# A change to a kernel

A Trainium2 kernel in Tile for eight cores. Each change is traced through the code before it is run; then its result is given, and at the end why.

## The inputs

From the reference program:

~~~python
kernel_name = 'mk_macaron_d1_jaxref_r4_38c966'
~~~

The reference program's inputs, by name, type and shape, before any split over the cores:

~~~text
L0_attn_x: bfloat16 [4, 512, 512]
L0_attn_w_in: bfloat16 [2560, 512]
L0_attn_w_out: bfloat16 [512, 512]
L0_ffn_switch_w: bfloat16 [8, 262144]
L0_ffn_switch_b: bfloat16 [8]
L0_ffn_w1: bfloat16 [8, 32, 32]
L0_ffn_b1: bfloat16 [8, 32]
L0_ffn_w2: bfloat16 [8, 32, 32]
L0_ffn_b2: bfloat16 [8, 32]
L0_ffn_w3: bfloat16 [512, 512]
L0_ffn_b3: bfloat16 [512]
~~~

## The kernel

This version passes the check below.

~~~python
import ml_dtypes
import numpy as np
import concourse.bass as bass
from concourse import mybir
from concourse.libnrt import (
    TRN2_NUM_CORES_PER_NODE as NODE,
    PhysicalAddress,
    get_dma_mask_from_physical,
    logical_to_physical_core_id,
)
BF = mybir.dt.bfloat16
F32 = mybir.dt.float32
U32 = mybir.dt.uint32
I32 = mybir.dt.int32
OP = mybir.AluOpType
AF = mybir.ActivationFunctionType
AX = mybir.AxisListType
GROUPS = [list(range(8))]
LN_EPS = 1e-5
RMS_EPS = 1.1920928955078125e-07
def input_shard_spec():
    return {}
def _constants():
    p = np.arange(128)
    ident = np.eye(128)
    same = (p[:, None] % 32 == p[None, :] % 32)
    spread = np.stack([same & (p[:, None] // 32 == c) for c in range(4)], 1).astype(np.float32)
    diag = (p[:, None] % 32 == np.arange(32)[None, :]).astype(np.float32)
    heads = np.zeros((128, 4, 16))
    for j in range(4):
        heads[p, j, 4 * j + p // 32] = 1.0
    cb = np.concatenate(
        [ident, 2 * ident, diag, heads.reshape(128, 64), spread.reshape(128, 512)], 1
    ).astype(ml_dtypes.bfloat16)
    headsT = heads.transpose(2, 1, 0).reshape(16, 512).astype(ml_dtypes.bfloat16)
    batch = (p[:, None] // 32 == np.arange(4)[None, :]).astype(np.float32)
    odd = np.broadcast_to(np.array([[0.0, 1.0]]), (128, 2))
    cf = np.concatenate([ident, batch, odd], 1).astype(np.float32)
    return cb, headsT, cf
def kernel(tc, ins, outs):
    ET = mybir.EngineType
    with tc.manual_schedule(engines={ET.PE, ET.DVE, ET.Activation, ET.SP, ET.Pool}):
        _body(tc, ins, outs)
def _body(tc, ins, outs):
    ET = mybir.EngineType
    nc = tc.nc
    x = ins["L0_attn_x"]
    w_in, w_out = ins["L0_attn_w_in"], ins["L0_attn_w_out"]
    sw, sb = ins["L0_ffn_switch_w"], ins["L0_ffn_switch_b"]
    w1, b1 = ins["L0_ffn_w1"], ins["L0_ffn_b1"]
    w2, b2 = ins["L0_ffn_w2"], ins["L0_ffn_b2"]
    w3, b3 = ins["L0_ffn_w3"], ins["L0_ffn_b3"]
    out = outs[0]
    cb_np, headsT_np, cf_np = _constants()
    cb_d = nc.inline_tensor(cb_np, name="c_bf")
    headsT_d = nc.inline_tensor(headsT_np, name="c_headsT")
    cf_d = nc.inline_tensor(cf_np, name="c_f32")
    with tc.sbuf_pool(name="c", bufs=1) as cp, tc.sbuf_pool(name="w", bufs=2) as wp, tc.psum_pool(
        name="ps", bufs=4
    ) as pp, tc.psum_pool(name="acc", bufs=3) as ap_, tc.psum_pool(name="dm", bufs=1) as dp:
        def ps(dt=F32, shape=(128, 512)):
            return pp.tile(list(shape), dt, name="ps", tag="ps")
        def acc():
            return ap_.tile([128, 512], F32, name="acc", tag="acc")
        zb = cp.tile([128, 512], BF, name="zb")
        nc.vector.memset(zb[:], 0.0)
        dum = dp.tile([128, 512], F32, name="dum")
        def keep_warm(n):
            for _ in range(n):
                nc.tensor.matmul(dum[:], zb[:, 0:128], zb[:], start=True, stop=True)
        mhalf = cp.tile([128, 8], F32, name="mhalf")
        nc.gpsimd.memset(mhalf[:], -0.5)
        econst = cp.tile([128, 8], F32, name="econst")
        nc.gpsimd.memset(econst[:], float(np.e))
        warm = cp.tile([128, 1], F32, name="warm")
        nc.gpsimd.tensor_tensor(warm[:], econst[:, 0:1], mhalf[:, 0:1], OP.pow)
        sw3 = sw[:, :].rearrange("e (s d) -> s e d", d=512)
        xs = [cp.tile([128, 2, 256], BF, name="xs%d" % g) for g in range(2)]
        ws = cp.tile([128, 8, 256], BF, name="ws")
        cf = cp.tile([128, 134], F32, name="cf")
        xr = cp.tile([128, 2, 512], BF, name="xr")
        W = cp.tile([128, 2, 8, 512], BF, name="W")
        def after(i, what):
            tc.add_manual_dep(
                i.ins, what.ins.name, mybir.DependencyInfo(mybir.DependencyClass.Sync, mybir.DependencyReason.DATA),
                reason="loads start behind an exchange")
        x_rows = x[:, :, :].rearrange("b s d -> (b s) d")
        for arm in tc.SwitchCoreId([ET.SP, ET.Activation], n=NODE):
            r = arm.logical % 8
            for g, eng in enumerate((nc.sync, nc.scalar)):
                eng.dma_start(
                    out=xs[g][:],
                    in_=x[2 * g : 2 * g + 2, r * 64 : r * 64 + 64, :].rearrange("b s (h d) -> (s h) b d", h=2))
            nc.sync.dma_start(out=cf[:], in_=cf_d[:, :])
            for h, eng in enumerate((nc.sync, nc.scalar)):
                eng.dma_start(
                    out=ws[:, 4 * h : 4 * h + 4],
                    in_=sw3[r * 64 : r * 64 + 64, 4 * h : 4 * h + 4, :].rearrange("s e (h d) -> (s h) e d", h=2))
            nc.sync.dma_start(out=xr[:], in_=x_rows[r * 256 : r * 256 + 256, :].rearrange("(t p) d -> p t d", p=128))
        nc.scalar.preload_act_table(AF.Sqrt)
        half_sp = nc.sync.partition_id() % 2
        pid = nc.vector.partition_id()
        slot = (pid // 2) * 2
        half = pid % 2
        wn = cp.tile([128, 2, 2, 32], BF, name="wn")
        nc.gpsimd.dma_start(out=wn[:, 0], in_=w1[:, :, :].rearrange("(c e) f d -> (e f) c d", c=2))
        nc.gpsimd.dma_start(out=wn[:, 1], in_=w2[:, :, :].rearrange("(c e) f d -> (e f) c d", c=2))
        rows = cp.tile([1, 2568], BF, name="rows")
        for w, b in enumerate((b1, b2)):
            nc.gpsimd.dma_start(
                out=rows[:, w * 1024 : w * 1024 + 1024].rearrange("o (e h f) -> o e h f", e=8, h=4),
                in_=b[None, :, None, :].broadcast_to([1, 8, 4, 32]))
        C = cp.tile([128, 864], BF, name="C")
        nc.gpsimd.dma_start(out=C[:], in_=cb_d[:, :])
        nc.gpsimd.dma_start(out=rows[:, 2048:2560], in_=b3[None, :])
        nc.gpsimd.dma_start(out=rows[:, 2560:2568], in_=sb[None, :])
        headsT = cp.tile([16, 4, 128], BF, name="headsT")
        nc.gpsimd.dma_start(out=headsT[:].rearrange("p a b -> p (a b)"), in_=headsT_d[:, :])
        b3row, sbrow = rows[:, 2048:2560], rows[:, 2560:2568]
        idents = cp.tile([128, 2, 128], F32, name="idents")
        for i, f in enumerate((0.5, 2.0)):
            nc.gpsimd.tensor_scalar(idents[:, i], cf[:, 0:128], f, None, OP.mult)
        identh, identd = idents[:, 0], idents[:, 1]
        identb = cp.tile([128, 128], BF, name="identb")
        nc.gpsimd.tensor_scalar(identb[:], cf[:, 0:128], 0.5, None, OP.mult)
        ident, ident2, DG = C[:, 0:128], C[:, 128:256], C[:, 256:288]
        HEADS = C[:, 288:352].rearrange("p (j h) -> p j h", j=4)
        SPREAD = C[:, 352:864].rearrange("p (e m) -> p e m", e=4)
        W1all = cp.tile([128, 8, 4, 32], BF, name="W1all")
        nc.vector.memset(W1all[:], 0.0)
        W2all = cp.tile([128, 8, 32], BF, name="W2all")
        ball = cp.tile([128, 2, 8], F32, name="ball")
        epst = cp.tile([128, 1], F32, name="epst")
        nc.vector.memset(epst[:], LN_EPS)
        ones1 = cp.tile([1, 128], BF, name="ones1")
        nc.vector.memset(ones1[:], 1.0)
        ones2 = cp.tile([128, 128], BF, name="ones2")
        nc.gpsimd.memset(ones2[:], 1.0)
        onesf = cp.tile([128, 128], F32, name="onesf")
        nc.vector.memset(onesf[:], 1.0)
        every = [cp.tile([128, 8, 512], BF, name="every%d" % t) for t in range(2)]
        def diag_logits(pst, nm):
            msk = wp.tile([128, 8, 32], F32, name="msk" + nm)
            nc.vector.tensor_tensor(
                msk[:], pst.rearrange("p (e m) -> p e m", e=8), DG[:, None, :].broadcast_to([128, 8, 32]), OP.mult)
            part = wp.tile([128, 8], F32, name="part" + nm)
            nc.vector.reduce_sum(part[:], msk[:], AX.X)
            return part
        class Exchange:
            def __init__(self, dst):
                self.dst = dst
                self.cm = tc.collective(replica_groups=GROUPS, shared_outs=[dst], sems=1)
                self.cc = self.cm.__enter__()
            def send(self, src):
                (recv,) = self.cc.sems
                inc = self.cc.remote_dma_broadcast_einops(self.dst, src, remote_sem=recv, repeat="R p f -> S p R f")
                self.cc.wait_inc(recv, inc, acquire=[self.dst])
                self.cm.__exit__(None, None, None)
        def transpose_token_tile(src, dst, t, ev):
            pt = ps(BF, (128, 4, 128))
            for j in range(4):
                nc.tensor.transpose(pt[:, j, :], src[:, j * 128 : (j + 1) * 128], ident)
            ev(dst[:, t], pt[:])
        def layernorms(srcs, dst, keep, st, nm, fill, then):
            mv = wp.tile([128, 2, 2], F32, name="mv" + nm)
            rs = wp.tile([128, 2], F32, name="rs" + nm)
            for t in range(2):
                w = 512 // len(srcs[t])
                for i, src in enumerate(srcs[t]):
                    nc.vector.bn_stats(st[:, t, 6 * i : 6 * i + 6], src[:, 0:w])
                    nc.scalar.copy(keep[:, t, w * i : w * i + w], src[:, 0:w])
                nc.vector.bn_aggr(mv[:, t, :], st[:, t, :])
                nc.gpsimd.tensor_tensor(rs[:, t : t + 1], mv[:, t, 1:2], mhalf[:, 0:1], OP.pow)
            fill()
            for t in range(2):
                nc.vector.tensor_scalar(dst[:, t], keep[:, t], mv[:, t, 0:1], rs[:, t : t + 1], OP.subtract, OP.mult)
                then(t)
        RW = cp.tile([128, 2, 64], BF, name="RW")
        exs = [cp.tile([128, 8], F32, name="ex%d" % i) for i in range(2)]
        never = "max_index over 8 values"
        def ffn(L, xT, fin_acc, nm, ex, early, cut, w3s=None):
            top = wp.tile([128, 8], F32, name="top" + nm)
            idx = wp.tile([128, 8], U32, name="idx" + nm)
            nc.vector.max(top[:], L[:])
            nc.vector.max_index(idx[:], top[:], L[:])
            dl = wp.tile([128, 7], F32, name="dl" + nm)
            nc.vector.tensor_scalar(dl[:], top[:, 1:8], top[:, 0:1], None, OP.subtract)
            nc.gpsimd.tensor_tensor(ex[:, 1:8], econst[:, 1:8], dl[:], OP.pow)
            early()
            def expert(k, engines):
                return nc.values_load(
                    idx[0:1, k : k + 1], engines=engines, min_val=0, max_val=7, skip_runtime_bounds_check_because=never)
            H = wp.tile([128, 2, 2, 512], BF, name="H" + nm)
            z = wp.tile([128, 2, 512], BF, name="z" + nm)
            W2 = wp.tile([128, 2, 32], BF, name="W2" + nm)
            ei, ev = [], [expert(k, [ET.DVE]) for k in range(2)]
            for t in range(2):
                for k in range(2):
                    hp = ps()
                    if t == 0:
                        ei.append(expert(k, [ET.PE, ET.Activation]))
                    nc.tensor.matmul(
                        hp[:], W1all[:, bass.ds(ei[k], 1)].rearrange("p o h f -> p (o h f)"),
                        xT[:, t].rearrange("p j m -> p (j m)"), start=True, stop=True)
                    nc.scalar.activation(H[:, t, k], hp[:], AF.Gelu, bias=ball[:, 0, bass.ds(ei[k], 1)])
            w2 = [W2all[:, bass.ds(e, 1), :].rearrange("p o d -> p (o d)") for e in ev]
            nc.vector.tensor_copy(W2[:, 0], w2[0])
            nc.vector.tensor_scalar(W2[:, 1], w2[1], ex[:, 1:2], None, OP.mult)
            sm = wp.tile([128, 1], F32, name="sm" + nm)
            nc.vector.reduce_sum(sm[:], ex[:], AX.X)
            b2s = wp.tile([128, 1], F32, name="b2s" + nm)
            nc.vector.scalar_tensor_tensor(
                b2s[:], ball[:, 1, bass.ds(ev[1], 1)], ex[:, 1:2], ball[:, 1, bass.ds(ev[0], 1)], OP.mult, OP.add)
            rsm = wp.tile([128, 1], F32, name="rsm" + nm)
            nc.vector.reciprocal(rsm[:], sm[:])
            b2g = wp.tile([128, 1], F32, name="b2g" + nm)
            nc.vector.tensor_tensor(b2g[:], b2s[:], rsm[:], OP.mult)
            xb = wp.tile([128, 2, 512], BF, name="xb" + nm)
            b2b = wp.tile([128, 128], BF, name="b2b" + nm)
            if w3s is not None:
                nc.vector.tensor_scalar(b2b[:], ones2[:], b2g[:], None, OP.mult)
            o = [None, None]
            def experts_out(t, k):
                if k == 0:
                    o[t] = ps()
                for h in range(4):
                    g = slice(32 * h, 32 * h + 32)
                    nc.tensor.matmul(
                        o[t][g, :], W2[g, k], H[g, t, k], start=(k == 0), stop=(k == 1), tile_position=(32 * h, 32 * h))
            def residual(t):
                add = xT[:, t].rearrange("p j m -> p (j m)")
                if w3s is None:
                    nc.vector.tensor_scalar(xb[:, t], add, b2g[:], None, OP.add)
                    add = xb[:, t]
                for q in range(2):
                    m = slice(256 * q, 256 * q + 256)
                    nc.vector.scalar_tensor_tensor(z[:, t, m], o[t][:, m], rsm[:], add[:, m], OP.mult, OP.add)
            def bias2(t, lo, hi):
                nc.tensor.matmul(fin_acc[t, lo][:, 0 : hi - lo], b2b[:], w3s[:, lo:hi], start=False, stop=False)
            def project(t, lo, hi):
                for j in range(4):
                    nc.tensor.matmul(
                        fin_acc[t, lo][:, 0 : hi - lo], z[:, t, j * 128 : (j + 1) * 128], w3T[:, j, lo:hi],
                        start=False, stop=(j == 3))
            if w3s is None:
                for t in range(2):
                    for k in range(2):
                        experts_out(t, k)
                    residual(t)
                for c in cut:
                    project(*c)
            else:
                for k in range(2):
                    experts_out(0, k)
                residual(0)
                experts_out(1, 0)
                for c in cut[:2]:
                    bias2(*c)
                for c in cut[:2]:
                    project(*c)
                experts_out(1, 1)
                residual(1)
                for c in cut[2:]:
                    bias2(*c)
                for c in cut[2:]:
                    project(*c)
        ev1 = cp.tile([128, 8, 8], F32, name="ev1")
        ex1 = Exchange(ev1[:])
        keep_warm(14)
        st2 = cp.tile([128, 4, 2, 6], F32, name="st2")
        mvs = cp.tile([128, 4, 2], F32, name="mvs")
        sds = cp.tile([128, 4], F32, name="sds")
        rss = cp.tile([128, 4], F32, name="rss")
        nbs = cp.tile([128, 1], F32, name="nbs")
        xsn = cp.tile([128, 4, 256], BF, name="xsn")
        P = [slice(0, 2), slice(2, 4)]
        def half_stats(b):
            nc.vector.bn_stats(st2[:, b, 0, :], xs[b // 2][:, b % 2, :])
        def other_half(g):
            nc.vector.stream_shuffle(st2[:, P[g], 1, :], st2[:, P[g], 0, :], [p ^ 1 for p in range(32)])
        def deviations(g):
            for b in range(4)[P[g]]:
                nc.vector.bn_aggr(mvs[:, b, :], st2[:, b].rearrange("p h s -> p (h s)"))
            nc.scalar.activation(sds[:, P[g]], mvs[:, P[g], 1], AF.Sqrt, bias=epst[:])
        def inverse(g):
            nc.vector.reciprocal(rss[:, P[g]], sds[:, P[g]])
        def normalise_batch(b):
            nc.vector.tensor_scalar(xsn[:, b, :], xs[b // 2][:, b % 2, :], mvs[:, b, 0:1], rss[:, b : b + 1], OP.subtract, OP.mult)
        for b in range(3):
            half_stats(b)
        other_half(0)
        half_stats(3)
        deviations(0)
        other_half(1)
        deviations(1)
        inverse(0)
        BSEL = cp.tile([128, 128], F32, name="BSEL")
        nc.vector.tensor_scalar(BSEL[:], onesf[:], cf[:, bass.ds(128 + pid // 2, 1)], None, OP.mult)
        nbs_i = nc.vector.scalar_tensor_tensor(nbs[:], mvs[:, 1, 0:1], -1.0, rss[:, 1:2], OP.mult, OP.mult)
        after(nc.sync.dma_start(out=W[:, 0, 0:4], in_=sw3[bass.ds(half_sp * 256, 128), 0:4, :]), nbs_i)
        nc.scalar.activation(xsn[:, 1, :], xs[0][:, 1, :], AF.Identity, bias=nbs[:], scale=rss[:, 1:2])
        normalise_batch(0)
        inverse(1)
        nc.vector.transpose(out=RW[:, 0, 0:32], in_=wn[:, 0, 0, :])
        for b in (2, 3):
            normalise_batch(b)
        nc.vector.transpose(out=RW[:, 0, 32:64], in_=wn[:, 1, 0, :])
        nc.vector.transpose(out=RW[:, 1, 0:32], in_=wn[:, 0, 1, :])
        nc.vector.transpose(out=RW[:, 1, 32:64], in_=wn[:, 1, 1, :])
        lps = ps()
        for dc in range(8):
            for b in range(4):
                nc.tensor.matmul(
                    lps[32 * b : 32 * b + 32, 0:256], xsn[:, b, dc * 32 : dc * 32 + 32], ws[:, :, dc * 32 : dc * 32 + 32],
                    start=(dc == 0), stop=(dc == 7), tile_position=(0, 32 * b))
        wps = ps(F32, (128, 8, 64))
        for e in range(8):
            nc.tensor.matmul(wps[:, e], SPREAD[:, e % 4], RW[:, e // 4, :], start=True, stop=True)
        for h in range(4):
            nc.scalar.copy(W1all[32 * h : 32 * h + 32, :, h, :], wps[32 * h : 32 * h + 32, :, 0:32])
        nc.scalar.copy(W2all[:], wps[:, :, 32:64])
        bps = ps()
        for e in range(16):
            nc.tensor.matmul(bps[:, e : e + 1], rows[:, e * 128 : e * 128 + 128], ones1[:, 0:1], start=True, stop=True)
        cut1 = [(0, 0, 512), (1, 0, 256), (1, 256, 512)]
        a1 = {}
        for t, lo, hi in cut1:
            a1[t, lo] = acc()
            nc.tensor.matmul(a1[t, lo][:, 0 : hi - lo], ident2, xr[:, t, lo:hi], start=True, stop=False)
            nc.tensor.matmul(a1[t, lo][:, 0 : hi - lo], ones1[:], b3row[:, lo:hi], start=False, stop=False)
        sto = cp.tile([128, 2, 6], F32, name="sto")
        mvo = cp.tile([128, 2, 2], F32, name="mvo")
        nc.vector.bn_stats(sto[:, 0, :], xr[:, 0, :])
        part1 = diag_logits(lps[:, 0:256], "1")
        ex1.send(part1[:])
        sbpad = cp.tile([1, 8, 8], BF, name="sbpad")
        nc.gpsimd.memset(sbpad[:], 0.0)
        for r in range(0, 8, 2):
            nc.gpsimd.tensor_copy(sbpad[:, r, :], sbrow)
        dz = cp.tile([128, 4, 256], F32, name="dz")
        nc.gpsimd.memset(dz[:], 0.0)
        Tt = cp.tile([128, 4, 4], F32, name="Tt")
        nc.gpsimd.memset(Tt[:], 1e-6)
        tt = cp.tile([128, 4, 3], F32, name="tt")
        two = cp.tile([128, 1], F32, name="two")
        nc.gpsimd.memset(two[:], 2.0)
        for e in exs:
            nc.gpsimd.memset(e[:, 0:1], 1.0)
        lst = [cp.tile([128, 2, 18], F32, name="lst%d" % i) for i in range(2)]
        for i, e in enumerate((4 * LN_EPS, LN_EPS)):
            nc.gpsimd.memset(lst[i][:], 0.0)
            nc.gpsimd.memset(lst[i][:, :, 14:15], 512 * e)
        nc.vector.bn_stats(sto[:, 1, :], xr[:, 1, :])
        for t in range(2):
            nc.vector.bn_aggr(mvo[:, t, :], sto[:, t, :])
        nc.vector.tensor_copy(ball[:], bps[:, 0:16].rearrange("p (w e) -> p w e", w=2))
        sdo = cp.tile([128, 2], F32, name="sdo")
        nc.scalar.activation(sdo[:], mvo[:, :, 1], AF.Sqrt, bias=epst[:])
        rso = cp.tile([128, 2], F32, name="rso")
        nc.vector.reciprocal(rso[:], sdo[:])
        xn = cp.tile([128, 2, 512], BF, name="xn")
        xT = cp.tile([128, 2, 4, 128], BF, name="xTa")
        nc.scalar.preload_act_table_set("gelu_and_others")
        def normalise(t):
            nc.vector.tensor_scalar(xn[:, t], xr[:, t], mvo[:, t, 0:1], rso[:, t : t + 1], OP.subtract, OP.mult)
        normalise(0)
        normalise(1)
        l1 = ps()
        nc.tensor.matmul(l1[:, 64:72], ones1[:], sbrow, start=True, stop=True)
        nc.tensor.matmul(l1[:, 0:64], BSEL[:], ev1[:].rearrange("p r e -> p (r e)"), start=True, stop=True)
        xT_ev = []
        for t in range(2):
            transpose_token_tile(xn[:, t], xT, t, lambda o, i: xT_ev.append((o, i)))
        nc.scalar.copy(*xT_ev[0])
        keep_warm(2)
        L1 = wp.tile([128, 8], F32, name="L1")
        e1_done = nc.vector.reduce_sum(L1[:], l1[:, 0:72].rearrange("p (r e) -> p e r", e=8), AX.X)
        w3T = cp.tile([128, 4, 512], BF, name="w3T")
        after(nc.sync.dma_start_transpose(out=w3T[:], in_=w3[:, :]), e1_done)
        winT = cp.tile([128, 5, 4, 512], BF, name="winT")
        for n in (3, 1, 2, 0, 4):
            after(nc.sync.dma_start_transpose(out=winT[:, n], in_=w_in[n * 512 : (n + 1) * 512, :]), e1_done)
        woT = cp.tile([128, 4, 512], BF, name="woT")
        after(nc.sync.dma_start_transpose(out=woT[:], in_=w_out[:, :]), e1_done)
        for e in range(4, 16, 2):
            nc.sync.dma_start(
                out=W[:, e // 8, e % 8 : e % 8 + 2], in_=sw3[bass.ds(half_sp * 256 + e // 8 * 128, 128), e % 8 : e % 8 + 2, :])
        x1T_ev = []
        ffn(L1, xT, a1, "1", exs[0], lambda: nc.vector.tensor_copy(*xT_ev[1]), cut1)
        nc.scalar.preload_act_table_set("sigmoid_and_others")
        xn2 = cp.tile([128, 2, 512], BF, name="xn2")
        x2T = cp.tile([128, 2, 4, 128], BF, name="x2T")
        x1 = cp.tile([128, 2, 512], F32, name="x1")
        a2 = {}
        def inject2(lo, hi):
            nc.tensor.matmul(a2[0, 0][:, lo:hi], identh, x1[:, 0, lo:hi], start=(lo == 0), stop=False)
        def inject2_first():
            keep_warm(2)
            a2[0, 0] = acc()
            inject2(0, 256)
            inject2(256, 384)
        def normalised2(t):
            transpose_token_tile(xn2[:, t], x2T, t, nc.vector.tensor_copy if t else nc.scalar.copy)
            if t == 0:
                inject2(384, 512)
        layernorms(
            [[a1[0, 0]], [a1[1, 0], a1[1, 256]]], xn2, x1, lst[0], "b", inject2_first, normalised2)
        xh = cp.tile([128, 2, 512], BF, name="xh")
        nc.gpsimd.tensor_copy(xh[:, 0], x1[:, 1])
        nc.gpsimd.tensor_tensor(xh[:, 1], x1[:, 1], xh[:, 0], OP.subtract)
        w3p = cp.tile([128, 2, 512], F32, name="w3p")
        w3s = cp.tile([128, 512], BF, name="w3s")
        for i in range(2):
            nc.gpsimd.tensor_tensor(w3p[:, i], w3T[:, 2 * i], w3T[:, 2 * i + 1], OP.add)
        nc.gpsimd.tensor_tensor(w3s[:], w3p[:, 0], w3p[:, 1], OP.add)
        def pair(n, h):
            b = ps(F32, (128, 2, 256))
            for jj in range(2):
                j = 2 * h + jj
                for d in range(4):
                    nc.tensor.matmul(
                        b[:, jj], winT[:, n, d, j * 128 : (j + 1) * 128], x2T[:, :, d, :], start=(d == 0), stop=(d == 3))
            return b
        def big(dt, nm):
            return cp.tile([128, 4, 256], dt, name=nm)
        aa = big(F32, "aa")
        kk, vv, kv = big(BF, "kk"), big(BF, "vv"), big(BF, "kv")
        qq, sq, gt, ng = big(BF, "qq"), big(BF, "sq"), big(BF, "gt"), big(BF, "ng")
        Pc, Pf, uu, hh = big(BF, "Pc"), big(BF, "Pf"), big(BF, "uu"), big(BF, "hh")
        gq, vg, yy = big(BF, "gq"), big(BF, "vg"), big(BF, "yy")
        S = [slice(0, 2), slice(2, 4)]
        fl = "p j m -> p (j m)"
        ch = "p j (c s) -> p (j c) s"
        evc = cp.tile([128, 8, 4], F32, name="evc")
        ms = cp.tile([128, 32], F32, name="ms")
        yb = cp.tile([128, 32], F32, name="yb")
        ybu = cp.tile([128, 32], I32, name="ybu")
        t2 = cp.tile([128, 32], F32, name="t2")
        rib = cp.tile([128, 2, 16], BF, name="rib")
        ssp = ps()
        def rsqrt_pieces():
            yield nc.vector.tensor_scalar(ms[:], ssp[:, 0:32], 1.0 / 32, RMS_EPS, OP.mult, OP.add)
            yield nc.vector.tensor_scalar(ybu[:], ms[:].bitcast(I32), 1, None, OP.logical_shift_right)
            yield nc.vector.tensor_scalar(yb[:].bitcast(I32), ybu[:], -1.0, float(0x5F3759DF), OP.mult, OP.add)
            for it in range(2):
                yield nc.vector.tensor_tensor(t2[:], yb[:], yb[:], OP.mult)
                yield nc.vector.scalar_tensor_tensor(t2[:], t2[:], -0.5, ms[:], OP.mult, OP.mult)
                dst = yb[:] if it < 1 else rib[:].rearrange("p t h -> p (t h)")
                yield nc.vector.scalar_tensor_tensor(dst, t2[:], 1.5, yb[:], OP.add, OP.mult)
        rsq = rsqrt_pieces()
        def p_a(h):
            pa = pair(3, h)
            nc.scalar.activation(aa[:, S[h]], pa[:], AF.Sigmoid, bias=two[:])
        def p_a_first():
            pa = [ps(F32, (128, 256)) for _ in range(2)]
            for t in range(2):
                for j in range(2):
                    for d in range(4):
                        nc.tensor.matmul(
                            pa[j][:, t * 128 : t * 128 + 128], winT[:, 3, d, j * 128 : (j + 1) * 128], x2T[:, t, d, :],
                            start=(d == 0), stop=(d == 3))
            for j in range(2):
                nc.scalar.activation(aa[:, j], pa[j][:], AF.Sigmoid, bias=two[:])
        def prefix(sl):
            nc.vector.tensor_scalar(aa[:, sl], aa[:, sl], 0.6, 0.9995, OP.max, OP.min)
            nc.vector.tensor_scalar(
                dz[:, sl].rearrange(ch, c=4)[:, :, 0], aa[:, sl].rearrange(ch, c=4)[:, :, 0], 1e6, None, OP.mult)
            nc.vector.tensor_tensor_scan(
                Pc[:, sl].rearrange(fl), aa[:, sl].rearrange(fl), dz[:, sl].rearrange(fl), 0.0, OP.mult, OP.max)
        def full_prefix(h):
            tot = Pc[:, S[h]].rearrange("p j (c s) -> p j c s", c=4)[:, :, 0:3, 63]
            nc.gpsimd.tensor_scalar(tt[:, S[h]], tot, 1e-6, None, OP.mult)
            for c in range(3):
                nc.gpsimd.tensor_tensor(Tt[:, S[h], c + 1], Tt[:, S[h], c], tt[:, S[h], c], OP.mult)
            nc.gpsimd.tensor_tensor(
                Pf[:, S[h]].rearrange("p j (c s) -> p j c s", c=4), Pc[:, S[h]].rearrange("p j (c s) -> p j c s", c=4),
                Tt[:, S[h], :, None].broadcast_to([128, 2, 4, 64]), OP.mult)
        def head_sums():
            for t in range(2):
                for j in range(4):
                    nc.tensor.matmul(
                        ssp[:, t * 16 : t * 16 + 16], sq[:, j, t * 128 : (t + 1) * 128], HEADS[:, j, :],
                        start=(j == 0), stop=(j == 3))
        def p_kv(h):
            pk = pair(1, h)
            nc.scalar.activation(kk[:, S[h]], pk[:], AF.Tanh)
            pv = pair(2, h)
            nc.scalar.copy(vv[:, S[h]], pv[:])
        def p_q(h):
            pq = pair(0, h)
            nc.scalar.activation(sq[:, S[h]], pq[:], AF.Square)
            nc.scalar.copy(qq[:, S[h]], pq[:])
        def kv_product(h):
            nc.vector.tensor_tensor(kv[:, S[h]], kk[:, S[h]], vv[:, S[h]], OP.mult)
        def update(j):
            nc.vector.scalar_tensor_tensor(uu[:, j], Pc[:, j], 1.0, kv[:, j], OP.min, OP.mult)
        def scan(j):
            nc.vector.tensor_tensor_scan(hh[:, j], aa[:, j], uu[:, j], 0.0, OP.mult, OP.add)
        p_a_first()
        p_a(1)
        for j in range(2):
            prefix(slice(j, j + 1))
        p_kv(0)
        prefix(S[1])
        kv_product(0)
        p_q(0)
        full_prefix(0)
        full_prefix(1)
        nc.gpsimd.tensor_copy(evc[:, 0, 0:1], winT[:, 4, 0, 0:1])
        nc.gpsimd.tensor_copy(evc[:, 0, 0:1], woT[:, 0, 0:1])
        ex2 = Exchange(evc[:])
        for j in range(2):
            update(j)
            scan(j)
        p_q(1)
        pk = pair(1, 1)
        nc.scalar.activation(kk[:, S[1]], pk[:], AF.Tanh)
        head_sums()
        for j in range(2, 4):
            pv = ps(F32, (128, 256))
            for d in range(4):
                nc.tensor.matmul(
                    pv[:], winT[:, 2, d, j * 128 : (j + 1) * 128], x2T[:, :, d, :], start=(d == 0), stop=(d == 3))
            nc.scalar.copy(vv[:, j], pv[:])
        def weight(j):
            nc.vector.scalar_tensor_tensor(kv[:, j], Pc[:, j], 1.0, kk[:, j], OP.min, OP.mult)
        next(rsq)
        next(rsq)
        weight(2)
        next(rsq)
        weight(3)
        next(rsq)
        nc.vector.tensor_tensor(uu[:, 2], kv[:, 2], vv[:, 2], OP.mult)
        next(rsq)
        nc.vector.tensor_tensor(uu[:, 3], kv[:, 3], vv[:, 3], OP.mult)
        next(rsq)
        scan(2)
        scan(3)
        nc.gpsimd.tensor_tensor(t2[:], yb[:], yb[:], OP.mult)
        nc.gpsimd.tensor_tensor(t2[:], t2[:], ms[:], OP.mult)
        nc.gpsimd.tensor_scalar(t2[:], t2[:], -0.5, 1.5, OP.mult, OP.add)
        nc.gpsimd.tensor_tensor(rib[:].rearrange("p t h -> p (t h)"), t2[:], yb[:], OP.mult)
        hl = cp.tile([128, 4], F32, name="hl")
        nc.vector.tensor_copy(hl[:], hh[:, :, 255])
        riT = cp.tile([16, 256], BF, name="riT")
        a2[1, 0], a2[1, 256] = acc(), acc()
        def inject2_half(i):
            m = slice(256 * i, 256 * i + 256)
            for part in range(2):
                nc.tensor.matmul(a2[1, 256 * i][:, 0:256], identb[:], xh[:, part, m], start=(part == 0), stop=False)
        def head_scales():
            inject2_half(0)
            rT = ps(BF, (128, 2, 128))
            for t in range(2):
                nc.tensor.transpose(rT[0:16, t, :], rib[:, t, :], ident)
            nc.scalar.copy(riT[:], rT[0:16].rearrange("p t m -> p (t m)"))
            inject2_half(1)
        def p_g(h):
            pg = pair(4, h)
            nc.scalar.activation(ng[:, S[h]], pg[:], AF.Sigmoid, scale=-1.0)
            if h:
                head_scales()
            nc.scalar.activation(gt[:, S[h]], pg[:], AF.Sigmoid)
        p_g(0)
        nc.vector.tensor_tensor(vg[:, S[0]], vv[:, S[0]], ng[:, S[0]], OP.mult)
        nc.gpsimd.tensor_tensor(qq[:, S[0]], qq[:, S[0]], gt[:, S[0]], OP.mult)
        p_g(1)
        ex2.send(hl[:])
        rpb = cp.tile([128, 2, 4, 128], BF, name="rpb")
        def wo(src, t, js, stop=False):
            for lo, hi in ((0, 256), (256, 512)) if t else ((0, 512),):
                for j in js:
                    nc.tensor.matmul(
                        a2[t, lo][:, 0 : hi - lo], src[:, j, t * 128 : (t + 1) * 128], woT[:, j, lo:hi],
                        start=False, stop=(stop and j == 3))
        def v_out(h):
            for t in range(2):
                wo(vg, t, (2 * h, 2 * h + 1))
        T = [slice(0, 128), slice(128, 256)]
        car = cp.tile([128, 4], F32, name="car")
        def q_gate(eng, t, js):
            eng.tensor_tensor(gq[:, js, T[t]], qq[:, js, T[t]], rpb[:, t, js], OP.mult)
        def carried(t, j):
            nc.scalar.activation(Pf[:, j, T[t]], Pf[:, j, T[t]], AF.Copy, scale=car[:, j : j + 1])
        def add_carry(t, js):
            nc.vector.tensor_tensor(hh[:, js, T[t]], hh[:, js, T[t]], Pf[:, js, T[t]], OP.add)
        def product(t, js):
            nc.vector.tensor_tensor(yy[:, js, T[t]], hh[:, js, T[t]], gq[:, js, T[t]], OP.mult)
        nc.gpsimd.tensor_tensor(qq[:, S[1]], qq[:, S[1]], gt[:, S[1]], OP.mult)
        nc.vector.tensor_tensor(vg[:, S[1]], vv[:, S[1]], ng[:, S[1]], OP.mult)
        nc.vector.tensor_scalar(
            car[:], evc[:, bass.ds(slot, 1), :].rearrange("p o f -> p (o f)"), cf[:, bass.ds(132 + half, 1)], None, OP.mult)
        def fused_carry(j):
            nc.vector.scalar_tensor_tensor(
                hh[:, j, T[0]], Pf[:, j, T[0]], car[:, j : j + 1], hh[:, j, T[0]], OP.mult, OP.add)
        fused_carry(0)
        fused_carry(1)
        wo(vg, 0, (0,))
        for t in range(2):
            rp = ps(F32, (128, 4, 128))
            for j in range(4):
                nc.tensor.matmul(rp[:, j], headsT[:, j, :], riT[:, 128 * t : 128 * t + 128], start=True, stop=True)
            nc.scalar.copy(rpb[:, t], rp[:])
        wo(vg, 0, (1,))
        wo(vg, 1, (0, 1))
        v_out(1)
        q_gate(nc.gpsimd, 1, slice(0, 4))
        q_gate(nc.vector, 0, S[0])
        fused_carry(2)
        product(0, S[0])
        fused_carry(3)
        q_gate(nc.vector, 0, S[1])
        product(0, S[1])
        for j in range(4):
            carried(1, j)
        nc.scalar.preload_act_table_set("gelu_and_others")
        for h in range(2):
            add_carry(1, S[h])
        for h in range(2):
            product(1, S[h])
        for t in range(2):
            wo(yy, t, range(4), True)
        xn3 = cp.tile([128, 2, 512], BF, name="xn3")
        x2 = cp.tile([128, 2, 512], F32, name="x2")
        lp2 = ps()
        def logits2(t):
            for dc in range(16):
                q = dc % 4
                nc.tensor.matmul(
                    lp2[32 * q : 32 * q + 32, 0:256], xn3[:, t, dc * 32 : dc * 32 + 32], W[:, t, :, dc * 32 : dc * 32 + 32],
                    start=(t == 0 and dc < 4), stop=(t == 1 and dc >= 12), tile_position=(0, 32 * q))
        ev2 = cp.tile([128, 8, 8], F32, name="ev2")
        ex3 = Exchange(ev2[:])
        a3 = {}
        def inject3():
            a3[0, 0] = acc()
            nc.tensor.matmul(a3[0, 0][:, 0:256], ones1[:], b3row[:, 0:256], start=True, stop=False)
            nc.tensor.matmul(a3[0, 0][:, 0:256], identd, x2[:, 0, 0:256], start=False, stop=False)
        layernorms([[a2[0, 0]], [a2[1, 0], a2[1, 256]]], xn3, x2, lst[1], "c", inject3, logits2)
        part2 = diag_logits(lp2[:, 0:256], "2")
        ex3.send(part2[:])
        l2 = ps()
        nc.tensor.matmul(l2[:, 0:64], ones1[:], sbpad[:].rearrange("p r e -> p (r e)"), start=True, stop=False)
        x3T = cp.tile([128, 2, 4, 128], BF, name="x3T")
        for t in range(2):
            transpose_token_tile(xn3[:, t], x3T, t, nc.scalar.copy)
        for lo in (0, 256):
            a3[1, lo] = acc()
            nc.tensor.matmul(a3[1, lo][:, 0:256], identd, x2[:, 1, lo : lo + 256], start=True, stop=False)
        nc.tensor.matmul(l2[:, 0:64], onesf[:], ev2[:].rearrange("p r e -> p (r e)"), start=False, stop=True)
        for lo in (0, 256):
            nc.tensor.matmul(a3[1, lo][:, 0:256], ones1[:], b3row[:, lo : lo + 256], start=False, stop=False)
        a3[0, 256] = dp.tile([128, 512], F32, name="dum")
        nc.tensor.matmul(a3[0, 256][:, 0:256], ones1[:], b3row[:, 256:512], start=True, stop=False)
        nc.tensor.matmul(a3[0, 256][:, 0:256], identd, x2[:, 0, 256:512], start=False, stop=False)
        L2 = wp.tile([128, 8], F32, name="L2")
        nc.vector.reduce_sum(
            L2[:], l2[:, 0:64].rearrange("p (r e) -> p r e", e=8)[:, bass.ds(slot, 2), :].rearrange("p r e -> p e r"), AX.X)
        cut = [(0, 0, 256), (0, 256, 512), (1, 0, 256), (1, 256, 512)]
        ffn(L2, x3T, a3, "2", exs[1], lambda: None, cut, w3s)
        fin = cp.tile([128, 2, 512], BF, name="fin")
        for t, lo, hi in cut:
            if (t, lo) == (1, 0):
                nc.vector.tensor_scalar(fin[:, t, lo:hi], a3[t, lo][:, 0 : hi - lo], 0.5, None, OP.mult)
            else:
                nc.scalar.activation(fin[:, t, lo:hi], a3[t, lo][:, 0 : hi - lo], AF.Copy, scale=0.5)
        o_rows = out[:, :, :].rearrange("b s d -> (b s) d").rearrange("(r t p) d -> t p r d", t=2, p=128)
        r23, r56, r7 = slice(2, 4), slice(5, 7), slice(7, 8)
        r14 = slice(1, 5, 3)
        groups = [[slice(1, 3), slice(4, 7), slice(3, 8, 4)], [r14, r23, slice(5, 8)], [r14, r23, r56, r7]]
        first_sem = [0, 3, 6]
        piece = [(0, 0, 256), (0, 256, 512), (1, 0, 512)]
        def sends(rank):
            if rank < 5:
                return [(min(i, 2), *c) for i, c in enumerate(cut)]
            return [(i, *c) for i, c in enumerate(piece)]
        with tc.collective(replica_groups=GROUPS, shared_outs=[e[:] for e in every], sems=10) as cc:
            for arm in tc.SwitchCoreId([ET.Pool, ET.SP, ET.Activation], n=NODE):
                rank = arm.logical % 8
                to = logical_to_physical_core_id(arm.logical - rank, arm.node_id_4, trn_type="TRN2")
                pa = PhysicalAddress.from_phys(to)
                if rank:
                    mask = get_dma_mask_from_physical(arm.pa.phys, to)
                    for c, t, lo, hi in sends(rank):
                        g = [rank in range(8)[rs] for rs in groups[c]].index(True)
                        cc.remote_dma(
                            every[t][:, rank, lo:hi], fin[:, t, lo:hi], remote_sem=cc.sems[first_sem[c] + g],
                            pid=pa.pnc, routing_id=pa.rid, dma_engine_mask=mask)
                else:
                    cc.wait_entry_barrier(synchronizes=[])
                    for c, (t, lo, hi) in enumerate(piece):
                        for g, rs in enumerate(groups[c]):
                            n = sum(
                                bin(get_dma_mask_from_physical(
                                    logical_to_physical_core_id(arm.logical + r, arm.node_id_4, trn_type="TRN2"), to)).count("1")
                                for r in range(8)[rs] for send in sends(r) if send[0] == c)
                            cc.wait_inc(cc.sems[first_sem[c] + g], n, acquire=[every[t][:, rs, lo:hi]])
                    def store(c, g=None):
                        t, lo, hi = piece[c]
                        if g is None:
                            nc.sync.dma_start(out=o_rows[t, :, 0, :], in_=fin[:, t])
                        else:
                            rs = groups[c][g]
                            nc.sync.dma_start(out=o_rows[t, :, rs, lo:hi], in_=every[t][:, rs, lo:hi])
                    for what in (
                            (0,), (0, 0), (0, 1), (1, 0), (0, 2), (1, 1), (2,), (1, 2), (2, 0), (2, 1), (2, 2), (2, 3)):
                        store(*what)
~~~

## The check

Each version is built for the chip and then run in the instruction-level simulator with its race detector on. The run must end, and the outputs must be finite and agree with the reference within bounds. A version can fail by a data race, a semaphore race, a deadlock, NaN or inf, wrong values, a read of memory that it has not written, or a refusal by the build. The simulator fills memory that was never written with NaN and refuses most reads of bytes that still belong to an earlier tile. Tile gives a tile its slot at its first write; tiles of one tag take their slots in the order in which the code first writes them, while other ready work may be reordered; a deadlock over slots is found when the kernel is built.

## Change 1, to the kernel above

~~~diff
--- before.py
+++ after.py
@@ -26,13 +26,13 @@
     same = (p[:, None] % 32 == p[None, :] % 32)
     spread = np.stack([same & (p[:, None] // 32 == c) for c in range(4)], 1).astype(np.float32)
     diag = (p[:, None] % 32 == np.arange(32)[None, :]).astype(np.float32)
-    heads = np.zeros((128, 4, 16))
+    heads = np.zeros((128, 4, 32))
     for j in range(4):
         heads[p, j, 4 * j + p // 32] = 1.0
     cb = np.concatenate(
-        [ident, 2 * ident, diag, heads.reshape(128, 64), spread.reshape(128, 512)], 1
+        [ident, 2 * ident, diag, heads.reshape(128, 128), spread.reshape(128, 512)], 1
     ).astype(ml_dtypes.bfloat16)
-    headsT = heads.transpose(2, 1, 0).reshape(16, 512).astype(ml_dtypes.bfloat16)
+    headsT = np.tile(heads.transpose(2, 1, 0).reshape(32, 512), (4, 1)).astype(ml_dtypes.bfloat16)
     batch = (p[:, None] // 32 == np.arange(4)[None, :]).astype(np.float32)
     odd = np.broadcast_to(np.array([[0.0, 1.0]]), (128, 2))
     cf = np.concatenate([ident, batch, odd], 1).astype(np.float32)
@@ -110,11 +110,11 @@
             nc.gpsimd.dma_start(
                 out=rows[:, w * 1024 : w * 1024 + 1024].rearrange("o (e h f) -> o e h f", e=8, h=4),
                 in_=b[None, :, None, :].broadcast_to([1, 8, 4, 32]))
-        C = cp.tile([128, 864], BF, name="C")
+        C = cp.tile([128, 928], BF, name="C")
         nc.gpsimd.dma_start(out=C[:], in_=cb_d[:, :])
         nc.gpsimd.dma_start(out=rows[:, 2048:2560], in_=b3[None, :])
         nc.gpsimd.dma_start(out=rows[:, 2560:2568], in_=sb[None, :])
-        headsT = cp.tile([16, 4, 128], BF, name="headsT")
+        headsT = cp.tile([128, 4, 128], BF, name="headsT")
         nc.gpsimd.dma_start(out=headsT[:].rearrange("p a b -> p (a b)"), in_=headsT_d[:, :])
         b3row, sbrow = rows[:, 2048:2560], rows[:, 2560:2568]
         idents = cp.tile([128, 2, 128], F32, name="idents")
@@ -124,8 +124,8 @@
         identb = cp.tile([128, 128], BF, name="identb")
         nc.gpsimd.tensor_scalar(identb[:], cf[:, 0:128], 0.5, None, OP.mult)
         ident, ident2, DG = C[:, 0:128], C[:, 128:256], C[:, 256:288]
-        HEADS = C[:, 288:352].rearrange("p (j h) -> p j h", j=4)
-        SPREAD = C[:, 352:864].rearrange("p (e m) -> p e m", e=4)
+        HEADS = C[:, 288:416].rearrange("p (j h) -> p j h", j=4)
+        SPREAD = C[:, 416:928].rearrange("p (e m) -> p e m", e=4)
         W1all = cp.tile([128, 8, 4, 32], BF, name="W1all")
         nc.vector.memset(W1all[:], 0.0)
         W2all = cp.tile([128, 8, 32], BF, name="W2all")
@@ -432,20 +432,20 @@
         fl = "p j m -> p (j m)"
         ch = "p j (c s) -> p (j c) s"
         evc = cp.tile([128, 8, 4], F32, name="evc")
-        ms = cp.tile([128, 32], F32, name="ms")
-        yb = cp.tile([128, 32], F32, name="yb")
-        ybu = cp.tile([128, 32], I32, name="ybu")
-        t2 = cp.tile([128, 32], F32, name="t2")
-        rib = cp.tile([128, 2, 16], BF, name="rib")
+        ms = cp.tile([128, 64], F32, name="ms")
+        yb = cp.tile([128, 64], F32, name="yb")
+        ybu = cp.tile([128, 64], I32, name="ybu")
+        t2 = cp.tile([128, 64], F32, name="t2")
+        rib = cp.tile([128, 64], BF, name="rib")
         ssp = ps()
         def rsqrt_pieces():
-            yield nc.vector.tensor_scalar(ms[:], ssp[:, 0:32], 1.0 / 32, RMS_EPS, OP.mult, OP.add)
+            yield nc.vector.tensor_scalar(ms[:], ssp[:, 0:64], 1.0 / 32, RMS_EPS, OP.mult, OP.add)
             yield nc.vector.tensor_scalar(ybu[:], ms[:].bitcast(I32), 1, None, OP.logical_shift_right)
             yield nc.vector.tensor_scalar(yb[:].bitcast(I32), ybu[:], -1.0, float(0x5F3759DF), OP.mult, OP.add)
             for it in range(2):
                 yield nc.vector.tensor_tensor(t2[:], yb[:], yb[:], OP.mult)
                 yield nc.vector.scalar_tensor_tensor(t2[:], t2[:], -0.5, ms[:], OP.mult, OP.mult)
-                dst = yb[:] if it < 1 else rib[:].rearrange("p t h -> p (t h)")
+                dst = yb[:] if it < 1 else rib[:]
                 yield nc.vector.scalar_tensor_tensor(dst, t2[:], 1.5, yb[:], OP.add, OP.mult)
         rsq = rsqrt_pieces()
         def p_a(h):
@@ -476,11 +476,11 @@
                 Pf[:, S[h]].rearrange("p j (c s) -> p j c s", c=4), Pc[:, S[h]].rearrange("p j (c s) -> p j c s", c=4),
                 Tt[:, S[h], :, None].broadcast_to([128, 2, 4, 64]), OP.mult)
         def head_sums():
-            for t in range(2):
+            for t in range(4):
                 for j in range(4):
                     nc.tensor.matmul(
-                        ssp[:, t * 16 : t * 16 + 16], sq[:, j, t * 128 : (t + 1) * 128], HEADS[:, j, :],
-                        start=(j == 0), stop=(j == 3))
+                        ssp[t * 32 : t * 32 + 32, 0:64], HEADS[:, j, :], sq[:, j, t * 64 : (t + 1) * 64],
+                        start=(j == 0), stop=(j == 3), tile_position=(0, t * 32))
         def p_kv(h):
             pk = pair(1, h)
             nc.scalar.activation(kk[:, S[h]], pk[:], AF.Tanh)
@@ -539,33 +539,25 @@
         nc.gpsimd.tensor_tensor(t2[:], yb[:], yb[:], OP.mult)
         nc.gpsimd.tensor_tensor(t2[:], t2[:], ms[:], OP.mult)
         nc.gpsimd.tensor_scalar(t2[:], t2[:], -0.5, 1.5, OP.mult, OP.add)
-        nc.gpsimd.tensor_tensor(rib[:].rearrange("p t h -> p (t h)"), t2[:], yb[:], OP.mult)
+        nc.gpsimd.tensor_tensor(rib[:], t2[:], yb[:], OP.mult)
         hl = cp.tile([128, 4], F32, name="hl")
         nc.vector.tensor_copy(hl[:], hh[:, :, 255])
-        riT = cp.tile([16, 256], BF, name="riT")
         a2[1, 0], a2[1, 256] = acc(), acc()
         def inject2_half(i):
             m = slice(256 * i, 256 * i + 256)
             for part in range(2):
                 nc.tensor.matmul(a2[1, 256 * i][:, 0:256], identb[:], xh[:, part, m], start=(part == 0), stop=False)
-        def head_scales():
-            inject2_half(0)
-            rT = ps(BF, (128, 2, 128))
-            for t in range(2):
-                nc.tensor.transpose(rT[0:16, t, :], rib[:, t, :], ident)
-            nc.scalar.copy(riT[:], rT[0:16].rearrange("p t m -> p (t m)"))
-            inject2_half(1)
         def p_g(h):
             pg = pair(4, h)
             nc.scalar.activation(ng[:, S[h]], pg[:], AF.Sigmoid, scale=-1.0)
-            if h:
-                head_scales()
             nc.scalar.activation(gt[:, S[h]], pg[:], AF.Sigmoid)
         p_g(0)
         nc.vector.tensor_tensor(vg[:, S[0]], vv[:, S[0]], ng[:, S[0]], OP.mult)
         nc.gpsimd.tensor_tensor(qq[:, S[0]], qq[:, S[0]], gt[:, S[0]], OP.mult)
         p_g(1)
         ex2.send(hl[:])
+        for i in range(2):
+            inject2_half(i)
         rpb = cp.tile([128, 2, 4, 128], BF, name="rpb")
         def wo(src, t, js, stop=False):
             for lo, hi in ((0, 256), (256, 512)) if t else ((0, 512),):
@@ -595,14 +587,16 @@
                 hh[:, j, T[0]], Pf[:, j, T[0]], car[:, j : j + 1], hh[:, j, T[0]], OP.mult, OP.add)
         fused_carry(0)
         fused_carry(1)
-        wo(vg, 0, (0,))
         for t in range(2):
             rp = ps(F32, (128, 4, 128))
-            for j in range(4):
-                nc.tensor.matmul(rp[:, j], headsT[:, j, :], riT[:, 128 * t : 128 * t + 128], start=True, stop=True)
+            for g in range(2 * t, 2 * t + 2):
+                m = slice(32 * g, 32 * g + 32)
+                for j in range(4):
+                    nc.tensor.matmul(
+                        rp[:, j, 64 * (g % 2) : 64 * (g % 2) + 64], headsT[m, j, :], rib[m, :], start=True, stop=True,
+                        tile_position=(32 * g, 0))
             nc.scalar.copy(rpb[:, t], rp[:])
-        wo(vg, 0, (1,))
-        wo(vg, 1, (0, 1))
+        v_out(0)
         v_out(1)
         q_gate(nc.gpsimd, 1, slice(0, 4))
         q_gate(nc.vector, 0, S[0])
~~~

### Trace

1. The hunks in order.
 - `_constants`: `heads` goes from 16 to 32 head columns; `cb` gets 128 columns of heads; `headsT` becomes 32 rows tiled four times to 128.
 - `C` goes from 864 to 928 columns; `headsT` becomes `[128, 4, 128]`.
 - `HEADS` is `C[:, 288:416]` and `SPREAD` is `C[:, 416:928]`.
 - `ms`, `yb`, `ybu`, `t2` become `[128, 64]`; `rib` becomes `[128, 64]`; `rsqrt_pieces` reads `ssp[:, 0:64]`.
 - `head_sums`: four column tiles write `ssp[t * 32 : t * 32 + 32, 0:64]`, with `HEADS` now stationary.
 - `riT`, `rT` and `head_scales` go; both `inject2_half` calls move behind `ex2.send`.
 - The `rp` loop multiplies `headsT[m, j, :]` by `rib[m, :]` at `tile_position=(32 * g, 0)`; `wo(vg, 0, (0,))` and its companions become `v_out(0)` after the loop.

2. Constants. Columns of `cb`: 128 + 128 + 32 + 128 + 512 = 928, equal to the width of `C`. `ident` 0:128, `ident2` 128:256, `DG` 256:288, `HEADS` 288:416 (4 × 32), `SPREAD` 416:928 (4 × 128). `heads[p, j, 4 * j + p // 32]` reaches index 15 at most, so columns 16 to 31 are zero. `heads.transpose(2, 1, 0)` is (32, 4, 128), reshaped to (32, 512) and tiled to (128, 512). The DMA into `headsT[:].rearrange("p a b -> p (a b)")` is 128 by 512 on both sides. Every shape matches.

3. Space. `C` adds 128 bytes per partition, the four 4-byte scratch tiles 128 each, `rib` 64, and `riT` gives back 512. `headsT` keeps 1024 bytes a partition, since the row count does not change that. The growth is small, about 200 bytes, and no sum is needed.

4. `head_sums`. For t = 0, j = 0: stationary `HEADS[:, 0, :]` is [128, 32], moving `sq[:, 0, 0:64]` is [128, 64], output `ssp[0:32, 0:64]`; tile (0, 0). For t = 2: output partitions 64:96, `sq[:, j, 128:192]`, tile (0, 64). Last trip t = 3: partitions 96:128, tokens 192:256, tile (0, 96). The column position equals the output start partition, as the Trainium skill asks. Four matmuls accumulate per quadrant, with `start=(j == 0)`. Does one group's start clear another's bits? On trn2 the clear covers the bank and only the quadrants written, and the groups are in different quadrants besides running one after another. Are these different row tiles? No: K is 128 in each, so all use every row. This closes with `tile_position=(0, t * 32)`.

5. Is every element of `ssp[:, 0:64]` written before `ms` reads it? Four quadrants of 32 partitions by 64 columns cover it. In each quadrant rows 16 to 31 receive sums over zero columns, so exactly 0. `ms` there is 1.19e-7, which is positive; the bit trick gives a start near 2900 and Newton steps keep it finite. `rib` there is about 2900 in bf16, and later meets zero rows of `headsT`. The product is 0, so no NaN enters.

6. The `rsqrt_pieces` generator is advanced six times: `ms`, `ybu`, `yb`, `t2`, `t2`, `yb`. The final step is on GpSimd: `nc.gpsimd.tensor_tensor(rib[:], t2[:], yb[:], OP.mult)`, all [128, 64] in SBUF. The names and shapes agree, and GpSimd touches no PSUM. Tile puts the wait between that write and the PE reads of `rib`.

7. Removed block and slots. `rT` disappears from tag `ps`, so one fewer tile rotates through four slots, and `rp` follows the two tiles of `p_g`. Their readers are the two sigmoids of each `p_g`, neither of which needs `rp`. The acc tag has three slots: `a2[0, 0]`, then `a2[1, 0]`, `a2[1, 256]`; the earlier `a1` tiles are last read in `layernorms` "b". Does `wo` with `start=False` precede an injection? `inject2_half(i)` is issued for i = 0, 1 before `v_out(0)`, with `start=(part == 0)`. `a2[0, 0]` was started by `inject2`. The order holds, and `v_out(0)` covers (t 0, j 0 and 1) and (t 1, j 0 and 1), the same set as the removed calls. No deadlock is visible.

8. The `rp` loop, values. t = 0: g = 0, `m` = 0:32, output `rp[:, j, 0:64]`; g = 1, `m` = 32:64, output `rp[:, j, 64:128]`. t = 1: g = 2 and 3, `m` = 64:96 and 96:128. Token 64g + n goes to `rpb[:, t, j, 64 * (g % 2) + n]`, which is correct. Row positions 32g match the start partitions of `headsT` and `rib`, and the output starts at partition 0 with M = 128. Each output is legal on its own.

9. The `rp` loop, banks. `rp` is `ps(F32, (128, 4, 128))`: 512 fp32, exactly one 2 KiB bank, all four quadrants. On PE the sequence for t = 0 is g = 0 with j = 0..3 at row tile (0, 0), then g = 1 with j = 0..3 at row tile (32, 0). The matmul g = 0, j = 3 writes `rp[:, 3, 0:64]`; the next, g = 1, j = 0, writes `rp[:, 0, 64:128]`. Does anything keep them apart? Their row groups are disjoint, so the array may run them concurrently, starting about 4 ns apart by the Trainium skill's page TensorE: Matmul & The Clock Gate. Its PSUM page says that different row tiles cannot access one bank at once, and that software must synchronise them: measured, such writes to one bank × quadrant raise the collision error at 4 or more fp32 columns. Here there are 64 columns.

10. Could Tile insert the order? Two TensorE writes to one tile get queue order only, and across row tiles that is not enough; both row tiles go to the same tile `rp`. The columns are disjoint, so perhaps not even a write-after-write dependency is formed. No instruction of another engine stands between them: `nc.scalar.copy(rpb[:, t], rp[:])` comes only after both g. The same arises for t = 1 with rows 64 and 96.

11. Contrast with existing row tiling: `experts_out` uses `tile_position=(32 * h, 32 * h)` and writes `o[t][g, :]`, so each row tile lands in its own quadrant, which the Trainium skill measures as clean across engines and places no error on. In `rp` all four quadrants are shared. Matmuls such as `ones1` (one row) beside K = 128 ones share row group 0, so they cannot overlap. The new pattern is thus the first with disjoint rows and a common bank × quadrant.

12. Remaining places: `q_gate` reads `rpb[:, t, js]` in unchanged shape, and `carried` and `product` are untouched. The arithmetic would be right if the writes were ordered. The one fault found is the unordered pair of PE writes into the bank of `rp`, present on every schedule because the instructions are adjacent on PE. The forecast is a PSUM bank conflict; the remaining doubt is whether the simulator models overlap of row tiles.

Verdict before the run: it fails with a data race (chance of passing: 17 in 100).

### Result

The version failed with a data race.

~~~text
concourse.bass_interp.WorkerRaceCondition: Worker process crashed during simulation: 1 (exit code 1), 2 (exit code 1), 3 (exit code 1), 4 (exit code 1), 5 (exit code 1), 6 (exit code 1), 7 (exit code 1), 8 (exit code 1)
Worker 1 raised bass_rust.PsumBankConflict: PSUM bank conflict (core 0): PE WRITE(ps_1480) and the earlier PE WRITE(ps_1480) both use PSUM bank 1, partitions 0-31, and nothing orders them: the earlier instruction is PE instruction #486 and engine PE is only synchronized with PE instructions through #438. PSUM collision: two Tensor Engine matmuls from different row tiles (stationary operands at SBUF partitions 0 and 32, tiling mode 32x128) write the same PSUM bank quadrant (partitions 0-127 and 0-127) without ordering. The PE array runs different row tiles of one tiling mode concurrently; on tr [cut]
Prior Instruction I-1484 :  PE Matmult out=[dt.float32@ps_1480_set+384:[[512, 128], [1, 64]]] in=[dt.bfloat16@rib_1283_set:[[64, 32], [1, 64]], dt.bfloat16@headsT_910_set+384:[[512, 32], [1, 128]]] start_tensor_calc=True stop_tensor_calc=True tile_size=(32, 128) tile_position=(0, 0) ldweights=False  layer=timed_kernel
Current Instruction I-1485 :  PE Matmult out=[dt.float32@ps_1480_set+64:[[512, 128], [1, 64]]] in=[dt.bfloat16@rib_1283_set+2048:[[64, 32], [1, 64]], dt.bfloat16@headsT_910_set+16384:[[512, 32], [1, 128]]] start_tensor_calc=True stop_tensor_calc=True tile_size=(32, 128) tile_position=(32, 0) ldweights=False  layer=timed_kernel
Prior Instruction Traceback:
File "kernel.py", line 43, in kernel
_body(tc, ins, outs)
File "kernel.py", line 595, in _body
nc.tensor.matmul(
~~~

## Trying a fix

Step 9 found this fault. I-1484, g = 0 and j = 3 at row tile 0, and I-1485, g = 1 and j = 0 at row tile 32, both write bank 1 through ps_1480. A separate tile for each g separates the banks.

~~~diff
--- before.py
+++ after.py
@@ -589,12 +589,12 @@
         fused_carry(1)
         for t in range(2):
-            rp = ps(F32, (128, 4, 128))
             for g in range(2 * t, 2 * t + 2):
+                rp = ps(F32, (128, 4, 64))
                 m = slice(32 * g, 32 * g + 32)
                 for j in range(4):
                     nc.tensor.matmul(
-                        rp[:, j, 64 * (g % 2) : 64 * (g % 2) + 64], headsT[m, j, :], rib[m, :], start=True, stop=True,
+                        rp[:, j], headsT[m, j, :], rib[m, :], start=True, stop=True,
                         tile_position=(32 * g, 0))
-            nc.scalar.copy(rpb[:, t], rp[:])
+                nc.scalar.copy(rpb[:, t, :, 64 * (g % 2) : 64 * (g % 2) + 64], rp[:])
         v_out(0)
         v_out(1)
~~~

Four `rp` tiles take the four slots of tag `ps`, so neighbouring row tiles write different banks. A reused slot waits for its earlier ScalarE or VectorE reader, which itself waited for PE. Each tile pads to one bank, so PSUM stays at eight. All readers precede the next need of a slot in code order, so a deadlock is unlikely. The four copies cover all 128 tokens of both halves of `rpb`. A later fault hidden by this one remains the main risk. Chance of passing: 87 in 100.

The patched version passed the check.

The run confirms that one `rp` tile per g passes the check; the patched version was not run on a chip. It cures the fault: the four slots of tag `ps` give neighbouring row tiles different banks, and no order between them is needed. It gives up the shared `rp` tile of each t, with four ScalarE copies in place of two. The same edit mends rows 64 and 96. The risk of a hidden later fault did not come true.

## Why change 1 failed

The Trainium skill's PSUM page gives the deciding rule: different row tiles of one tiling mode may not write one bank quadrant at the same time, and software must order them; queue order does not suffice. In the original kernel `headsT` and `riT` had 16 rows starting at partition 0, so all matmuls of the `rp` loop used one row tile. The fault is real on a chip too: that page has error 1004 measured at 4 or more fp32 columns.

The trace in hindsight. Step 9 decided it, predicting the reported pair down to g and j.

Step 11 is incomplete where it says of `experts_out` that the skill "places no error on" different row tiles in separate quadrants: the PSUM page quotes AWS forbidding different row tiles the same bank at the same time, without a quadrant exception, while its measured error is for one bank × quadrant. The clean measurement concerns two different engines.

Step 10's "not even a write-after-write dependency is formed" was a guess about the builder; the message confirms only that nothing orders the pair. Its conclusion holds, since Tile adds nothing beyond queue order between two TensorE accesses to one bank of one tile with no other engine's instruction between them.

The doubt in step 12, whether the simulator models overlapping row tiles, did not matter here: its race detector reports the pair because nothing orders them. The t = 1 pair, rows 64 and 96, is not named in the message. With the `rp` tiles separated the patched version passed, so step 12's count of one fault held under the check.

To carry over. When a change splits a contraction into 32-row tiles, check whether matmuls at different row positions write the same PSUM bank quadrant; issue order on PE and disjoint columns do not make that safe.
